# Two-layer cross-attention decoder with routed feed-forward blocks

A Trainium2 kernel in raw Bass, and a series of changes to it. Each change is traced through the code, then its result is given.

Each attention layer walks 32 groups of two 128-token tiles, and `step(g)` on every engine handles parts of groups g - 2 to g + 3, so the work is software-pipelined. TensorE projects and stacks queries and keys in `qk_ps`, writes scores to `scores`, transposes probabilities into `pT_ps` and forms the outputs. ScalarE copies PSUM out and takes the exponentials, VectorE adds the bias, takes row maxima and subtracts some of them, and GpSimd normalises the input and does the other layer-0 subtractions in `mem.probs`. Semaphores carry every cross-engine order; both layers share them, and `Turn.times` gives thresholds that go on counting from layer 0 into layer 1. The feed-forward blocks walk 16 groups of four tiles, with routing weights and operands split into high and low float32r parts.

## The inputs

The reference program's inputs, by name, type and shape:

~~~text
x: float32 [128, 64, 128]
ctx_1024: float32 [128, 64, 128]
L0_xattn_wq: float32 [128, 128]
L0_xattn_wk: float32 [128, 128]
L0_xattn_wv: float32 [128, 128]
L0_xattn_wo: float32 [128, 128]
L0_xattn_rel_bias: float32 [32, 16]
L0_ffn_gate_w: float32 [15, 128]
L0_ffn_fc1_w: float32 [15, 256, 128]
L0_ffn_fc1_b: float32 [15, 256]
L0_ffn_geglu_mult: float32 [15, 128]
L0_ffn_fc2_w: float32 [15, 128, 128]
L0_ffn_fc2_b: float32 [15, 128]
L0_ffn_s_fc1_w: float32 [512, 128]
L0_ffn_s_fc1_b: float32 [512]
L0_ffn_s_geglu_mult: float32 [256]
L0_ffn_s_fc2_w: float32 [128, 256]
L0_ffn_s_fc2_b: float32 [128]
L1_xattn_wq: float32 [16, 128, 8]
L1_xattn_bq: float32 [16, 8]
L1_xattn_wk: float32 [16, 128, 8]
L1_xattn_bk: float32 [16, 8]
L1_xattn_wv: float32 [16, 128, 8]
L1_xattn_bv: float32 [16, 8]
L1_xattn_wo: float32 [128, 128]
L1_xattn_bo: float32 [128]
L1_ffn_gate_w: float32 [16, 128]
L1_ffn_w_gate_up: float32 [16, 128, 128]
L1_ffn_w_down: float32 [16, 64, 128]
L1_ffn_shared_w_gate: float32 [352, 128]
L1_ffn_shared_w_up: float32 [352, 128]
L1_ffn_shared_w_down: float32 [128, 352]
L1_ffn_shared_gate_w: float32 [1, 128]
~~~

## The kernel

This version passes the check below. Parts that the changes do not touch are left out, as marked.

~~~python
import math
from contextlib import ExitStack
import numpy as np
import concourse.bass as bass
from concourse import mybir
ALU = mybir.AluOpType
ACT = mybir.ActivationFunctionType
AX = mybir.AxisListType
F32 = mybir.dt.float32
F32R = mybir.dt.float32r
U32 = mybir.dt.uint32
P = 128
B, S, D = 128, 64, 128
H, DH = 16, 8
HQ, HJ = 4, 4
NC = 4
TOK = B * S
TILES = TOK // P
HP = H // 2
AT = 2
AN = AT * P
AG = TILES // AT
FT = 4
FN = FT * P
FG = TILES // FT
NE = 16
ROWS = 64
EPS = 1e-5
NB = (17, 11)
NCOMB = (15, 11)
TOPK = (3, 2)
LOGITS = (15, 17)
EXPERTS = (15, 16)
NBUCKET = 32
def add(k, n):
    return k + n if n else k
def at_least(engine, sem, value):
    if isinstance(value, int) and value <= 0:
        return
    engine.wait_ge(sem, value)
def stand_alone(engine, mem):
    engine.sem_inc(mem.tick, 1)
class Turn:
    def __init__(self, k, u):
        self.k, self.u = k, u
    def __add__(self, n):
        v = self.u + n
        return Turn(add(self.k, v // 2), v % 2)
    def times(self, per, extra=0):
        return add(self.k * (2 * per), per * self.u + extra)
    def loads(self, per):
        return add(self.k * (16 * per), 16 * per)
# ... lines 53 to 61 left out
class Memory:
    def __init__(self, nc, ctx):
        def sb(name, shape, dt=F32):
            return ctx.enter_context(nc.sbuf_tensor(name, shape, dt))
# ... lines 66 to 107 left out
        def ps(name, banks):
            return ctx.enter_context(nc.psum_tensor(name, [P, banks * 512], F32))
        self.banks = [ps(f"bank{i}", n) for i, n in enumerate((2, 2, 1, 1, 1, 1))]
def constants(nc, mem, dram, sem):
    loaded, bias_summed, bias_ready, zeroed, values_set = (
        sem[n] for n in ("const_loaded", "bias_summed", "bias_ready", "zeroed", "values_set"))
    BIAS_FIRST = 40
    def sync(sp):
        sp.dma_start(mem.rel[:], dram["rel_bias"]).then_inc(loaded, 16)
        sp.dma_start(mem.buckets[:], dram["buckets"]).then_inc(loaded, 16)
        sp.dma_start(mem.ident[:], dram["ident"]).then_inc(loaded, 16)
        sp.dma_start(mem.iota[:], dram["iota"]).then_inc(loaded, 16)
    def tensor(pe, part):
        pe.wait_ge(loaded, 64)
        keys = range(BIAS_FIRST) if part == 0 else range(BIAS_FIRST, S)
        for s in keys:
            for b in range(2):
# ... lines 125 to 127 left out
    def scalar(act):
        act.wait_ge(bias_summed, 2)
        nc.scalar.copy(mem.bias[:].rearrange("p (h s) -> p h s", h=H),
                       mem.banks[0][:, :].rearrange("p (s h) -> p h s", h=H)).then_inc(bias_ready, 1)
    def gpsimd(pool):
        nc.gpsimd.memset(mem.minus_half[:], -0.5).then_inc(zeroed, 1)
        nc.gpsimd.memset(mem.kst[:].bitcast(F32), 0.0).then_inc(zeroed, 1)
        nc.gpsimd.memset(mem.qst[:].bitcast(F32), 0.0).then_inc(zeroed, 1)
        pool.wait_ge(zeroed, 1)
# ... lines 137 to 144 left out
def attention(nc, sem, once, mem, dram, layer, x_dram, out_dram, x_ready, beside):
    BASE = layer * (AG // 2)
    w_loaded, w_scaled = sem("w_loaded"), sem("w_scaled")
    x_loaded, ctx_loaded, res_loaded, stored = ([sem(f"{n}{u}") for u in range(2)] for n in
                                                ("x_loaded", "ctx_loaded", "res_loaded", "stored"))
    k_spread = [sem(f"k_spread{u}") for u in range(2)]
    stack_ready, stacked, k_staged, q_placed = sem("stack_ready"), sem("stacked"), sem("k_staged"), sem("q_placed")
    stats, ln_scale, ln_chain, xn_ready = sem("stats"), sem("ln_scale"), sem("ln_chain"), sem("xn_ready")
    tr_done, xcT_ready = sem("tr_done"), sem("xcT_ready")
    qk_done, qk_hi, qk_lo = sem("qk_done"), sem("qk_hi"), sem("qk_lo")
    v_done, v_ready = sem("v_done"), sem("v_ready")
    scores_done, scores_read, max_ready, shifted = sem("scores_done"), sem("scores_read"), sem("max_ready"), sem("shifted")
    exp_done, shifted_beside = sem("exp_done"), sem("shifted_beside")
    pT_done, pT_ready, pv_done, o_ready = sem("pT_done"), sem("pT_ready"), sem("pv_done"), sem("o_ready")
    oT_back, rden_ready, normed, oT_done, oT_ready = sem("o_back"), sem("rden"), sem("normed"), sem("oT_done"), sem("oT_ready")
    y_done, res_biased, added = sem("y_done"), sem("res_biased"), sem("added")
    scores, pT_ps, o_ps, tp_v, qk_ps, tail = mem.banks
    WEIGHTS = (5, 5 + 8)[layer]
    xt = x_dram.rearrange("(g t p) d -> p g t d", t=AT, p=P)
    ct = dram["ctx"].rearrange("(g t p) d -> p g t d", t=AT, p=P)
    ot = out_dram.rearrange("(g t p) d -> p g t d", t=AT, p=P)
    def group_of(ap, turn):
        g = turn.times(1, -layer * AG)
        if isinstance(g, int):
            return ap[:, g, :, :]
        return ap[:, bass.ds(g, 1), :, :].rearrange("p a t d -> p (a t) d")
    def exists(turn):
        return not isinstance(turn.k, int) or 0 <= turn.times(1, -2 * BASE) < AG
    def run_steps(engine, step, name, part):
        if part == 0:
            step(Turn(BASE, 0) + -3)
            step(Turn(BASE, 0) + -2)
            beside(name, engine, -2)
            return
        for n in range(-1, 2):
            step(Turn(BASE, 0) + n)
            beside(name, engine, n)
        with engine.Fori(BASE + 1, BASE + AG // 2 - 2) as k:
            step(Turn(k, 0))
            step(Turn(k, 1))
        for n in range(AG - 4, AG + 2):
            step(Turn(BASE, 0) + n)
            beside(name, engine, n)
    def opening(turn):
        return layer == 0 and isinstance(turn.k, int) and turn.times(1) == 0
    def sync(sp, part):
        def load_x(h):
            at_least(sp, xn_ready, h.times(1, -1))
            stand_alone(sp, mem)
            sp.dma_start(mem.x[:, h.u], group_of(xt, h)).then_inc(x_loaded[h.u], 16)
        def load_ctx(h):
            at_least(sp, tr_done, h.times(1, -1))
            stand_alone(sp, mem)
            sp.dma_start(mem.ctx[:, h.u], group_of(ct, h)).then_inc(ctx_loaded[h.u], 16)
        def load_res(h):
            at_least(sp, added, h.times(1, -1))
            stand_alone(sp, mem)
            sp.dma_start(mem.xres[:, h.u], group_of(xt, h)).then_inc(res_loaded[h.u], 16)
# ... lines 203 to 213 left out
        def store(h):
            at_least(sp, added, h.times(1, 1))
            stand_alone(sp, mem)
            sp.dma_start(group_of(ot, h), mem.xnew[:, h.u]).then_inc(stored[h.u], 16)
        def load_weights():
            for n, t in (("wq", mem.wq), ("wk", mem.wk), ("wv", mem.wv), ("wo", mem.wo)):
                sp.dma_start(t[:], dram[f"{n}{layer}"]).then_inc(w_loaded, 16)
            if layer:
                sp.dma_start(mem.bqk[:], dram["bqk"]).then_inc(w_loaded, 16)
                sp.dma_start(mem.bv[:], dram["bv"].to_broadcast([P, D])).then_inc(w_loaded, 16)
                sp.dma_start(mem.bo[:], dram["bo"].to_broadcast([P, D])).then_inc(w_loaded, 16)
            sp.dma_start(mem.stage[:, 0:4 * HJ * P], dram["stack"]).then_inc(w_loaded, 16)
        if part == 0 and layer:
            for s, v in x_ready["first"]:
# ... lines 228 to 233 left out
        def step(g):
            if exists(g + 3):
                load_x(g + 3)
                load_ctx(g + 3)
            if exists(g + 1):
                spread_keys(g + 1)
            if exists(g + -2):
                store(g + -2)
            if exists(g):
                load_res(g)
        run_steps(sp, step, "sync", part)
    def tensor(pe, part):
        def transposes(h):
            at_least(pe, xn_ready, h.times(1, 1))
            at_least(pe, ctx_loaded[h.u], h.loads(1))
            at_least(pe, v_ready, h.times(1))
            for t in range(AT):
                nc.tensor.transpose(tp_v[:, t * P:(t + 1) * P], mem.xn[:, h.u, t, :], mem.ident[:])
            for t in range(AT):
                last = nc.tensor.transpose(tp_v[:, AN + t * P:AN + (t + 1) * P], mem.ctx[:, h.u, t, :], mem.ident[:])
            last.then_inc(tr_done, 1)
        def project_qk(h):
            at_least(pe, xcT_ready, h.times(1, 1))
            at_least(pe, q_placed, h.times(2))
            nc.tensor.matmul(qk_ps[:, 0:AN], mem.wq[:], mem.xcT[:, 0:AN], start=True, stop=True)
            nc.tensor.matmul(qk_ps[:, AN:2 * AN], mem.wk[:], mem.xcT[:, AN:2 * AN], start=True, stop=True)\
                .then_inc(qk_done, 1)
        def stack(h, n):
            if n == 0:
                at_least(pe, qk_hi, h.times(1, 1))
                at_least(pe, qk_lo, h.times(1, 1))
            elif n < 3:
                at_least(pe, k_staged, h.times(2, n))
            else:
                at_least(pe, q_placed, h.times(2, 1))
            i = 1 - n // 2
            for jj in range(2):
                out = qk_ps[:, jj * AN:(jj + 1) * AN]
                for part in range(2):
                    last = nc.tensor.matmul(out, mem.stack[:, i, part, 2 * (n % 2) + jj, :],
                                            mem.qk[:, part, i * AN:(i + 1) * AN], start=(part == 0), stop=(part == 1))
            last.then_inc(stacked, 1)
        def project_v(h):
            at_least(pe, xcT_ready, h.times(1, 1))
            for b in range(2 * AT):
                for h2 in range(2):
                    last = nc.tensor.matmul(tp_v[h2 * S:(h2 + 1) * S, b * 64:(b + 1) * 64],
                                            mem.xcT[:, AN + b * S:AN + (b + 1) * S],
                                            mem.wv[:, h2 * 64:(h2 + 1) * 64], start=True, stop=True)
            last.then_inc(v_done, 1)
        def score(g, t):
            if opening(g):
                pe.wait_ge(once["bias_ready"], 1)
            at_least(pe, q_placed, g.times(2, 2))
            at_least(pe, k_spread[g.u], g.loads(HQ))
            for half in range(2):
                at_least(pe, shifted if layer else scores_read, g.times(2 * AT, 2 * t - 1 + half - layer * AG))
                for j in range(half * HJ // 2, (half + 1) * HJ // 2):
                    for b in range(2):
                        last = nc.tensor.matmul(scores[:, j * 256:(j + 1) * 256], mem.qst[:, g.u, j * AT + t, b, :],
                                                mem.kst[:, g.u, :, j, t * P + b * S:t * P + (b + 1) * S],
                                                start=(b == 0), stop=(b == 1))
                last.then_inc(scores_done, 1)
        def transpose_probs(g, t):
            at_least(pe, exp_done, g.times(AT, t + 1))
            for half in range(2):
                at_least(pe, pT_ready, g.times(2 * AT, 2 * t - 1 + half))
                for i in range(4):
                    hp = 4 * half + i
                    last = nc.tensor.transpose(pT_ps[:, hp * P:(hp + 1) * P],
                                               mem.probs[:, t, hp * P:(hp + 1) * P], mem.ident[:])
                last.then_inc(pT_done, 1)
        def values(g, t):
            at_least(pe, pT_ready, g.times(2 * AT, 2 * t + 2))
            at_least(pe, v_ready, g.times(1, 1))
            if t == 0:
                at_least(pe, o_ready, g.times(1))
            for hp in range(HP):
                col = t * 256 + (hp // 4) * P
                for b in range(2):
                    last = nc.tensor.matmul(o_ps[32 * (hp % 4):32 * (hp % 4) + 32, col + b * S:col + (b + 1) * S],
                                            mem.vst[:, g.u, (2 * t + b) * HP + hp, :],
                                            mem.probsT[:, hp // 4, (hp % 4) * P + b * S:(hp % 4) * P + (b + 1) * S],
                                            start=True, stop=True)
            last.then_inc(pv_done, 1)
        def back_o(g):
            at_least(pe, o_ready, g.times(1, 1))
            at_least(pe, added, g.times(1))
            for i in range(2 * AT):
                last = nc.tensor.transpose(tail[:, i * P:(i + 1) * P], mem.o_sb[:, i * P:(i + 1) * P], mem.ident[:])
            last.then_inc(oT_back, 1)
        def transpose_o(g):
            at_least(pe, normed, g.times(1, 1))
            for t in range(AT):
                last = nc.tensor.transpose(tail[:, t * P:(t + 1) * P], mem.onorm[:, t * P:(t + 1) * P], mem.ident[:])
            last.then_inc(oT_done, 1)
        def project_o(g):
            at_least(pe, oT_ready, g.times(1, 1))
            for t in range(AT):
                last = nc.tensor.matmul(tail[:, AN + t * P:AN + (t + 1) * P], mem.oT[:, t * P:(t + 1) * P],
                                        mem.wo[:], start=True, stop=True)
            last.then_inc(y_done, 1)
# ... lines 336 to 340 left out
        def step(g):
            if exists(g + 1):
                project_qk(g + 1)
            if exists(g):
                score(g, 0)
            if exists(g + -2):
                transpose_o(g + -2)
            if exists(g + -1):
                transpose_probs(g + -1, 1)
            if exists(g + 1):
                stack(g + 1, 0)
            if exists(g + -2):
                project_o(g + -2)
            if exists(g + 1):
                project_v(g + 1)
                stack(g + 1, 1)
            if exists(g + -1):
                values(g + -1, 1)
            if exists(g + 1):
                stack(g + 1, 2)
            if exists(g):
                score(g, 1)
            if exists(g):
                transpose_probs(g, 0)
            if exists(g + 1):
                stack(g + 1, 3)
            if exists(g + 2):
                transposes(g + 2)
            if exists(g + -1):
                back_o(g + -1)
            if exists(g):
                values(g, 0)
        run_steps(pe, step, "tensor", part)
    def scalar(act, part):
        def copy_xcT(h):
            at_least(act, tr_done, h.times(1, 1))
            at_least(act, v_done, h.times(1))
            nc.scalar.copy(mem.xcT[:], tp_v[:]).then_inc(xcT_ready, 1)
        def split_high(h):
            at_least(act, qk_done, h.times(1, 1))
            at_least(act, stacked, h.times(4))
            if layer:
                nc.scalar.activation(mem.qk[:, 0, 0:AN], qk_ps[:, 0:AN], ACT.Identity, bias=mem.bqk[:, 0:1])
                nc.scalar.activation(mem.qk[:, 0, AN:2 * AN], qk_ps[:, AN:2 * AN], ACT.Identity,
                                     bias=mem.bqk[:, 1:2]).then_inc(qk_hi, 1)
            else:
                nc.scalar.copy(mem.qk[:, 0, :], qk_ps[:]).then_inc(qk_hi, 1)
        def stage_keys(h, n):
            at_least(act, stacked, h.times(4, n + 1))
            p = h + -1
            if n == 0 and not (isinstance(p.k, int) and p.k < 0):
                at_least(act, k_spread[p.u], p.loads(HQ))
            nc.scalar.copy(mem.kstage[:, 2 * n:2 * n + 2, :].rearrange("p j t -> p (j t)"), qk_ps[:]).then_inc(k_staged, 1)
        def exponentials(g, t):
            if layer:
                at_least(act, shifted, g.times(2 * AT, 2 * t + 2 - AG))
            else:
                at_least(act, shifted, g.times(2 * AT - 1, 2 * t + 1))
                if t == 0:
                    at_least(act, shifted_beside, g.times(1, 1))
            nc.scalar.activation(mem.probs[:, t, :], mem.probs[:, t, :], ACT.Exp).then_inc(exp_done, 1)
        def copy_pT(g, t):
            at_least(act, pv_done, g.times(AT, t))
            for half in range(2):
                at_least(act, pT_done, g.times(2 * AT, 2 * t + half + 1))
                nc.scalar.copy(mem.probsT[:, half, :], pT_ps[:, half * 512:(half + 1) * 512]).then_inc(pT_ready, 1)
        def copy_o(g):
            at_least(act, pv_done, g.times(AT, AT))
            at_least(act, oT_back, g.times(1))
            nc.scalar.copy(mem.o_sb[:], o_ps[:]).then_inc(o_ready, 1)
        def copy_oT(g):
            at_least(act, oT_done, g.times(1, 1))
            at_least(act, y_done, g.times(1))
            nc.scalar.copy(mem.oT[:], tail[:, 0:AN]).then_inc(oT_ready, 1)
        if part:
            act.wait_ge(w_loaded, 16 * WEIGHTS)
            nc.scalar.copy(mem.stack.rearrange("p i c j m -> p (i c j m)"), mem.stage[:, 0:4 * HJ * P])\
                .then_inc(stack_ready, 1)
        def place_queries(h, n):
            if opening(h):
                act.wait_ge(once["zeroed"], 3)
            at_least(act, stacked, h.times(4, 3 + n))
            at_least(act, scores_done, h.times(2 * AT, -2 * AT))
            src = qk_ps[:].rearrange("p (m b s) -> p m b s", b=2, s=S)
            for b in range(2):
                last = nc.scalar.copy(mem.qst[:, h.u, 2 * AT * n:2 * AT * (n + 1), b, b * S:(b + 1) * S],
                                      src[:, :, b, :])
            last.then_inc(q_placed, 1)
        def step(g):
            if exists(g + 1):
                split_high(g + 1)
            if exists(g + -2):
                copy_oT(g + -2)
            if exists(g + -1):
                copy_pT(g + -1, 1)
            if exists(g + 1):
                stage_keys(g + 1, 0)
                stage_keys(g + 1, 1)
            if exists(g):
                exponentials(g, 0)
            if exists(g + 1):
                place_queries(g + 1, 0)
            if exists(g + -1):
                copy_o(g + -1)
            if exists(g):
                copy_pT(g, 0)
            if exists(g + 1):
                place_queries(g + 1, 1)
            if exists(g + 2):
                copy_xcT(g + 2)
            if exists(g):
                exponentials(g, 1)
        run_steps(act, step, "scalar", part)
    def vector(dve, part):
        def layer_norm_stats(h):
            at_least(dve, x_loaded[h.u], h.loads(1))
            at_least(dve, xn_ready, h.times(1))
            for t in range(AT):
                last = nc.vector.bn_stats(mem.st[:, t, :], mem.x[:, h.u, t, :])
            last.then_inc(ln_chain, 1)
            dve.wait_ge(ln_chain, h.times(1, 1))
            stand_alone(dve, mem)
            for t in range(AT):
                last = nc.vector.bn_aggr(mem.mv[:, t, :], mem.st[:, t, :])
            last.then_inc(stats, 1)
        def split_low(h):
            at_least(dve, qk_hi, h.times(1, 1))
            hi = mem.qk[:, 0, :].bitcast(F32)
            if layer:
                for i in range(2):
                    part = slice(i * AN, (i + 1) * AN)
                    last = nc.vector.scalar_tensor_tensor(mem.qk[:, 1, part], qk_ps[:, part], mem.bqk[:, i:i + 1],
                                                          hi[:, part], ALU.add, ALU.subtract)
            else:
                last = nc.vector.tensor_tensor(mem.qk[:, 1, :], qk_ps[:], hi, ALU.subtract)
            last.then_inc(qk_lo, 1)
        def halves(tile, half):
            return tile.rearrange("p (k h s) -> p k h s", k=2, s=S)[:, half]
        def add_bias(g, t, half):
            if opening(g):
                dve.wait_ge(once["bias_ready"], 1)
            at_least(dve, scores_done, g.times(2 * AT, 2 * t + half + 1))
            at_least(dve, pT_done, g.times(2 * AT, 2 * t - 2))
            cols = slice(half * 512, (half + 1) * 512)
            nc.vector.tensor_tensor(mem.probs[:, t, cols], scores[:, cols], mem.bias[:, cols], ALU.add)\
                .then_inc(scores_read, 1)
        def row_max(g, t, half):
            n = g.times(2 * AT, 2 * t + half + 1)
            if layer:
                at_least(dve, scores_done, n)
                at_least(dve, pT_done, g.times(2 * AT, 2 * t - 2))
                raw = halves(scores[:, :], half)
            else:
                dve.wait_ge(scores_read, n)
                raw = halves(mem.probs[:, t, :], half)
            nc.vector.tensor_reduce(mem.rowmax[:, t, half * H // 2:(half + 1) * H // 2], raw, AX.X, ALU.max)\
                .then_inc(max_ready, 1)
        def shift(g, t, half):
            dve.wait_ge(max_ready, g.times(2 * AT, 2 * t + half + 1))
            top = mem.rowmax[:, t, half * H // 2:(half + 1) * H // 2]
            raw = halves(scores[:, :] if layer else mem.probs[:, t, :], half)
            nc.vector.tensor_tensor(halves(mem.probs[:, t, :], half), raw, top.unsqueeze(2).to_broadcast([P, H // 2, S]),
                                    ALU.subtract).then_inc(shifted if layer else shifted_beside, 1)
        def place_values(h):
            at_least(dve, v_done, h.times(1, 1))
            at_least(dve, pv_done, h.times(AT, -AT))
            for h2 in range(2):
                part = slice(h2 * S, (h2 + 1) * S)
                src = tp_v[part, 0:AN].rearrange("p (b n d) -> p b n d", b=2 * AT, n=HP)
                to = mem.vst[part, h.u, :, h2 * DH:(h2 + 1) * DH].rearrange("p (b n) d -> p b n d", b=2 * AT)
                if layer:
                    bias = mem.bv[part, h2 * 64:(h2 + 1) * 64].rearrange("p (n d) -> p n d", n=HP)
                    last = nc.vector.tensor_tensor(to, src, bias.unsqueeze(1).to_broadcast([S, 2 * AT, HP, DH]), ALU.add)
                else:
                    last = nc.vector.tensor_copy(to, src)
            last.then_inc(v_ready, 1)
        def divide(g):
# ... lines 518 to 522 left out
            nc.vector.tensor_tensor(mem.onorm[:].rearrange("p (n h d) -> p n h d", n=AT * HP, h=2),
                                    back[:, :, 0, :, :], mem.rden[:].unsqueeze(3).to_broadcast([P, AT * HP, 2, DH]),
                                    ALU.mult).then_inc(normed, 1)
        def add_residual(g):
            at_least(dve, y_done, g.times(1, 1))
            if layer:
                at_least(dve, res_biased, g.times(1, 1 - AG))
            else:
                at_least(dve, res_loaded[g.u], g.loads(1))
            p = g + -2
            if not (isinstance(p.k, int) and p.k < 0):
                at_least(dve, stored[p.u], p.loads(1))
            nc.vector.tensor_tensor(mem.xnew[:, g.u].rearrange("p t d -> p (t d)"), tail[:, AN:2 * AN],
                                    mem.xres[:, g.u].rearrange("p t d -> p (t d)"), ALU.add).then_inc(added, 1)
        if layer and part == 0:
            dve.wait_ge(w_loaded, 16 * WEIGHTS)
            nc.vector.tensor_scalar(mem.wq[:], mem.wq[:], float(DH) ** -0.5, None, ALU.mult).then_inc(w_scaled, 1)
            nc.vector.tensor_scalar(mem.bqk[:, 0:1], mem.bqk[:, 0:1], float(DH) ** -0.5, None, ALU.mult)\
                .then_inc(w_scaled, 1)
            dve.wait_ge(w_scaled, 2)
        def soften(g, t):
            for half in range(2):
                if not layer:
                    add_bias(g, t, half)
            for half in range(2):
                row_max(g, t, half)
            for half in range(2):
                if layer or (t, half) == (0, 1):
                    shift(g, t, half)
        def step(g):
            if exists(g + 2):
                layer_norm_stats(g + 2)
            if exists(g + 1):
                split_low(g + 1)
            if exists(g):
                soften(g, 0)
            if exists(g + 1):
                place_values(g + 1)
            if exists(g + -2):
                add_residual(g + -2)
            if exists(g):
                soften(g, 1)
            if exists(g + -1):
                divide(g + -1)
        run_steps(dve, step, "vector", part)
    def gpsimd(pool, part):
        def ln_scales(h):
            at_least(pool, stats, h.times(1, 1))
            at_least(pool, xn_ready, h.times(1))
            stand_alone(pool, mem)
            nc.gpsimd.tensor_scalar(mem.veps[:, 0:AT], mem.mv[:, 0:AT, 1], EPS, None, ALU.add).then_inc(pool_chain, 1)
            pool.wait_ge(pool_chain, h.times(1, 1))
            nc.gpsimd.tensor_tensor(mem.rstd[:, 0:AT], mem.veps[:, 0:AT], mem.minus_half[:, 0:AT], ALU.pow)\
                .then_inc(ln_scale, 1)
        def normalise(h):
# ... lines 578 to 581 left out
            for t in range(AT):
                last = nc.gpsimd.tensor_scalar(mem.xn[:, h.u, t, :], mem.x[:, h.u, t, :], mem.mv[:, t, 0:1],
                                               mem.rstd[:, t:t + 1], ALU.subtract, ALU.mult)
            last.then_inc(xn_ready, 1)
        def shift(g, t, half):
            at_least(pool, max_ready, g.times(2 * AT, 2 * t + half + 1))
            part = mem.probs[:, t, half * 512:(half + 1) * 512].rearrange("p (h s) -> p h s", s=S)
            top = mem.rowmax[:, t, half * H // 2:(half + 1) * H // 2]
            nc.gpsimd.tensor_tensor(part, part, top.unsqueeze(2).to_broadcast([P, H // 2, S]), ALU.subtract)\
                .then_inc(shifted, 1)
        def bias_residual(g):
            at_least(pool, res_loaded[g.u], g.loads(1))
            nc.gpsimd.tensor_tensor(mem.xres[:, g.u], mem.xres[:, g.u],
                                    mem.bo[:].unsqueeze(1).to_broadcast([P, AT, D]), ALU.add).then_inc(res_biased, 1)
        pool_chain = gp_chain
        if layer and part == 0:
            pool.wait_ge(w_loaded, 16 * WEIGHTS)
        def step(g):
            if exists(g + 2):
                ln_scales(g + 2)
                normalise(g + 2)
            if exists(g + -1) and layer:
                bias_residual(g + -1)
            if exists(g) and not layer:
                shift(g, 0, 0)
                shift(g, 1, 0)
                shift(g, 1, 1)
        run_steps(pool, step, "gpsimd", part)
    gp_chain = sem("pool_chain")
    done = {"all": [(stored[u], 16 * (BASE + AG // 2)) for u in range(2)],
            "first": [(stored[u], 16 * (BASE + 2)) for u in range(2)],
            "normalised": (xn_ready, 2 * BASE + AG)}
    return dict(sync=sync, tensor=tensor, scalar=scalar, vector=vector, gpsimd=gpsimd), done
def feed_forward(nc, ctx, mem, dram, layer, x_dram, out_dram, x_ready, beside):
    L = f"f{layer}_"
    def sem(name):
        return ctx.enter_context(nc.semaphore(L + name))
    def sb(name, shape, dt=F32):
        return mem_ff(name, shape, dt)
    def mem_ff(name, shape, dt):
        if name not in mem.ff:
            mem.ff[name] = mem.ctx_stack.enter_context(nc.sbuf_tensor("ff_" + name, shape, dt))
        return mem.ff[name]
    nb, ncomb, topk, nlog, nexp = NB[layer], NCOMB[layer], TOPK[layer], LOGITS[layer], EXPERTS[layer]
    act_fn = ACT.Silu if layer else ACT.Gelu
    biased = layer == 0
    w_staged, w_hi, w_lo, w_misc, w_mult, stage_scaled = (sem(n) for n in ("w_staged", "w_hi", "w_lo", "w_misc", "w_mult", "stage_scaled"))
    x_loaded, res_loaded, stored = ([sem(f"{n}{u}") for u in range(2)] for n in ("x_loaded", "res_loaded", "stored"))
    stats, ln_scale, ln_chain, pool_chain, xn_ready = (sem(n) for n in ("stats", "ln_scale", "ln_chain", "pool_chain", "xn_ready"))
    xT_done, xT_ready, x_hi, x_lo = (sem(n) for n in ("xT_done", "xT_ready", "x_hi", "x_lo"))
    logits_done, route, route_exp, route_gate = (sem(n) for n in ("logits_done", "route", "route_exp", "route_gate"))
    comb_ready, combT_done, combT_ready = (sem(n) for n in ("comb_ready", "combT_done", "combT_ready"))
    gate_done, up_done, comb_done, act_done = (sem(n) for n in ("gate_done", "up_done", "comb_done", "act_done"))
    hidden, hidden_scaled, h_hi, h_lo, down_done = (sem(n) for n in ("hidden", "hidden_scaled", "h_hi", "h_lo", "down_done"))
    y_ready, y_back, added = (sem(n) for n in ("y_ready", "y_back", "added"))
    x = sb("x", [P, 2, FT, D])
    xres = sb("xres", [P, 2, FT, D])
    xnew = sb("xnew", [P, 2, FT, D])
    xn = sb("xn", [P, FT, D])
    def xT_of(h):
        return mem.xcT if isinstance(h.k, int) and h.times(1) == 0 else mem.o_sb
    def router_bank(h):
        return y1 if isinstance(h.k, int) and h.times(1) == 0 else tail
    xTh = sb("xTh", [P, 2, FN], F32R)
    xTl = sb("xTl", [P, 2, FN], F32R)
    combT = sb("combT", [ROWS, 2, FN], F32R)
    activated = mem.probs[:, 0, :].rearrange("p (n t) -> p n t", n=2)
    hid = mem.probs[:, 1, :].rearrange("p (n t) -> p n t", n=2)
    product, yT = (mem.probsT[:, 0, :], mem.xcT[:]), mem.probsT[:, 1, :]
    hh_hl = [sb("hh", [P, 2, FN], F32R), sb("hl", [P, 2, FN], F32R)]
# ... lines 652 to 672 left out
    def group_of(ap, turn):
        g = turn.times(1)
        if isinstance(g, int):
            return ap[:, g, :, :]
        return ap[:, bass.ds(g, 1), :, :].rearrange("p a t d -> p (a t) d")
    def has_comb(b):
        return b < ncomb
    def two_ahead(g):
        return not (isinstance(g.k, int) and 2 * g.k + g.u + 2 >= FG)
    def slots(engine, per_slot):
        def step(g, first, last):
            for b in range(nb):
                per_slot(g, b, first, last)
        run_groups(engine, FG, step)
    def before(g, b, n):
        return (g, b - n) if b >= n else (g + -1, b - n + nb)
    def count(g, b, extra=0):
        return g.times(nb, b + extra)
    LAG = 3
    def buffer_free(engine, g, b):
        at_least(engine, down_done, count(g, b, 1 - (LAG if b >= nb % LAG else nb % LAG)))
    last_turn = Turn(FG // 2 - 1, 1)
    z = Turn(0, 0)
    SLOT_X, SLOT_LOGITS, SLOT_SHIFT, SLOT_EXP, SLOT_Y, SLOT_WEIGHTS, SLOT_COMB = 0, 1, 2, 3, 6, 5, min(nb - 1, 12)
    SLOT_STATS, SLOT_NORMALISE = ((3, 8), (12, 14))[nb > 12]
    ROUTE = ["largest", "shift", "sum_and_top", "inverse_and_places", "scale", "sum_of_top", "guard", "inverse_of_top",
# ... lines 699 to 702 left out
    STEPS = len(ROUTE) - 1
    SHIFTED = ROUTE.index("shift") + 1
    def sync(sp, at=None):
        def load(h):
            at_least(sp, xn_ready, h.times(1, -1))
            stand_alone(sp, mem)
            sp.dma_start(x[:, h.u], group_of(xt, h)).then_inc(x_loaded[h.u], 16)
        def load_res(h):
            at_least(sp, added, h.times(1, -1))
            stand_alone(sp, mem)
            sp.dma_start(xres[:, h.u], group_of(xt, h)).then_inc(res_loaded[h.u], 16)
        def store(h):
            at_least(sp, added, h.times(1, 1))
            stand_alone(sp, mem)
            sp.dma_start(group_of(ot, h), xnew[:, h.u]).then_inc(stored[h.u], 16)
# ... lines 718 to 744 left out
        def step(g, first, last):
            if last:
                beside("sync", sp)
            if two_ahead(g):
                load(g + 2)
            load_res(g)
            if not first:
                store(g + -1)
        run_groups(sp, FG, step)
        store(last_turn)
    def tensor(pe, at=None):
        def three(out, w, cols, hi, lo, start, stop):
            nc.tensor.matmul(out, w[0][:, cols, :], hi, start=start, stop=False)
            nc.tensor.matmul(out, w[0][:, cols, :], lo, start=False, stop=False)
            return nc.tensor.matmul(out, w[1][:, cols, :], hi, start=False, stop=stop)
# ... lines 760 to 768 left out
        def router_weights(g, b):
            if b == 0:
                at_least(pe, combT_ready, g.times(1, 1))
            at_least(pe, hidden, count(g, b))
            nc.tensor.matmul(comb_ps[:, :], mem.sel[:, b, :], combT[:, g.u], start=True, stop=True)\
                .then_inc(comb_done, 1)
# ... lines 775 to 785 left out
        def back_y(g):
            at_least(pe, y_ready, g.times(1, 1))
            at_least(pe, route, g.times(STEPS, 2 * STEPS + SHIFTED))
            for t in range(FT):
                last = nc.tensor.transpose(tail[:, t * P:(t + 1) * P], yT[:, t * P:(t + 1) * P], mem.ident[:])
            last.then_inc(y_back, 1)
        def back_last_but_one(g):
            at_least(pe, y_ready, g.times(1, 1))
            for t in range(FT):
                last = nc.tensor.transpose(tail[:, t * P:(t + 1) * P], yT[:, t * P:(t + 1) * P], mem.ident[:])
            last.then_inc(y_back, 1)
# ... lines 797 to 818 left out
        if at is not None:
            if at == AG - 1:
                transpose_x(z)
            if at == AG:
                pe.wait_ge(w_misc, 16 * (3 if biased else 1))
                logits(z)
            return
# ... lines 826 to 855 left out
    def scalar(act, at=None):
# ... lines 857 to 865 left out
        def high(g, b):
            n = (b + g.u) % 2
            at_least(act, hidden, count(g, b, 1))
            buffer_free(act, g, b)
            nc.scalar.copy(hh[b % LAG], hid[:, n]).then_inc(h_hi, 1)
        def copy_y(g):
            at_least(act, down_done, g.times(nb, nb))
            at_least(act, y_back, g.times(1))
            nc.scalar.copy(yT, y_ps[g.u][:, :]).then_inc(y_ready, 1)
        def copy_xT(h):
            at_least(act, xT_done, h.times(1, 1))
            at_least(act, logits_done, h.times(1))
            at_least(act, x_lo, h.times(1))
            nc.scalar.copy(xT_of(h)[:], router_bank(h)[:, :]).then_inc(xT_ready, 1)
        def high_x(h):
            act.wait_ge(xT_ready, h.times(1, 1))
            at_least(act, up_done, h.times(nb, -nb))
            nc.scalar.copy(xTh[:, h.u], xT_of(h)[:]).then_inc(x_hi, 1)
        def route_exponentials(h):
            at_least(act, route, h.times(STEPS, SHIFTED))
            nc.scalar.activation(pexp[:, :, 0:nexp], z17[:, :, 0:nexp], ACT.Exp).then_inc(route_exp, 1)
        def shared_gate(h):
            at_least(act, route, h.times(STEPS, SHIFTED))
            nc.scalar.activation(comb[:, :, NE:NE + 1], z17[:, :, NE:NE + 1], ACT.Tanh, scale=0.5)\
                .then_inc(route_gate, 1)
        def copy_combT(h):
            at_least(act, combT_done, h.times(1, 1))
            at_least(act, down_done, h.times(nb, 1 - 2 * nb))
            at_least(act, comb_done, h.times(ncomb, -ncomb))
            nc.scalar.copy(combT[:, h.u], router_bank(h)[0:ROWS, :]).then_inc(combT_ready, 1)
        def high_weights(i):
            act.wait_ge(w_staged, 16 * (i + 1 + (i == 3 and biased)))
            if i == 2 and biased:
                act.wait_ge(stage_scaled, 1)
            if i < 3:
                w = (mem.wg, mem.wu, mem.wd)[i]
                nc.scalar.copy(w[0][:, 0:nb, :].rearrange("p b f -> p (b f)"), mem.stage[:, 0:nb * P]).then_inc(w_hi, 1)
                return
            if biased:
# ... lines 905 to 940 left out
    def vector(dve, at=None):
# ... lines 942 to 963 left out
            def rows(column, width):
                return column.to_broadcast([P, FT, width])
# ... lines 966 to 1025 left out
        def multiply(g, b, last):
# ... lines 1027 to 1030 left out
            if has_comb(b):
                if biased:
                    nc.vector.scalar_tensor_tensor(product[n], up_ps[n], mem.bgu[:, 1, b:b + 1], activated[:, n],
                                                   ALU.add, ALU.mult).then_inc(hidden_scaled, 1)
                else:
                    nc.vector.tensor_tensor(product[n], up_ps[n], activated[:, n], ALU.mult)\
# ... lines 1037 to 1042 left out
            else:
                nc.vector.scalar_tensor_tensor(hid[:, n], up_ps[n], mem.bgu[:, 1, b:b + 1], activated[:, n],
                                               ALU.add, ALU.mult).then_inc(hidden, 1)
        def router_steps(g, b, place):
            if b == SLOT_SHIFT:
# ... lines 1048 to 1051 left out
        def add_residual(g):
# ... lines 1053 to 1057 left out
            nc.vector.tensor_tensor(xnew[:, g.u].rearrange("p t d -> p (t d)"), tail[:, :],
                                    xres[:, g.u].rearrange("p t d -> p (t d)"), ALU.add).then_inc(added, 1)
        def constant_columns():
            nc.vector.memset(comb[:], 0.0).then_inc(w_mult, 1)
# ... lines 1062 to 1114 left out
    def gpsimd(pool, at=None):
        def ln_scales(h):
            at_least(pool, stats, h.times(1, 1))
            at_least(pool, xn_ready, h.times(1))
            stand_alone(pool, mem)
            nc.gpsimd.tensor_scalar(mem.veps[:], mem.mv[:, :, 1], EPS, None, ALU.add).then_inc(pool_chain, 1)
            pool.wait_ge(pool_chain, h.times(1, 1))
            nc.gpsimd.tensor_tensor(mem.rstd[:], mem.veps[:], mem.minus_half[:], ALU.pow).then_inc(ln_scale, 1)
        def low_x(h):
            at_least(pool, x_hi, h.times(1, 1))
            nc.gpsimd.tensor_tensor(xTl[:, h.u], xT_of(h)[:], xTh.bitcast(F32)[:, h.u], ALU.subtract).then_inc(x_lo, 1)
        def low(g, b):
            n = (b + g.u) % 2
            at_least(pool, h_hi, count(g, b, 1))
            buffer_free(pool, g, b)
            nc.gpsimd.tensor_tensor(hl[b % LAG], hid[:, n], hh[b % LAG].bitcast(F32), ALU.subtract).then_inc(h_lo, 1)
        if at is not None:
            if at == AG - 3:
# ... lines 1133 to 1150 left out
def decoder_kernel(nc, dram, out):
    with ExitStack() as ctx:
        mem = Memory(nc, ctx)
        mem.ff, mem.ctx_stack = {}, ctx
        mem.tick = ctx.enter_context(nc.semaphore("tick"))
        once = {n: ctx.enter_context(nc.semaphore(n))
# ... lines 1157 to 1160 left out
        def shared(name):
            if name not in named:
                named[name] = ctx.enter_context(nc.semaphore("attn_" + name))
            return named[name]
# ... lines 1165 to 1171 left out
        def beside_second(name, engine, n):
            if n >= AG - 4:
                f1[name](engine, n)
        def before_second(name, engine):
            a1[name](engine, 0)
# ... lines 1177 to 1192 left out
        def _(sp):
            phases(sp, "sync")
            for s, v in out_ready["all"]:
                sp.wait_ge(s, v)
        @block.tensor
        def _(pe):
            phases(pe, "tensor")
        @block.scalar
        def _(act):
            phases(act, "scalar")
        @block.vector
        def _(dve):
            phases(dve, "vector")
        @block.gpsimd
        def _(pool):
            phases(pool, "gpsimd")
# ... lines 1209 to 1233 left out
def layout(inp):
    a = {k: np.asarray(v) for k, v in inp.items()}
    c = np.ascontiguousarray
    def qk_order(w):
        return c(w.reshape(-1, HJ, HQ, DH).transpose(0, 2, 3, 1).reshape(-1, D))
    def heads_last(w):
        return w.transpose(1, 0, 2).reshape(D, H * DH)
    def pairs_apart(w):
        return c(w.reshape(-1, HP, 2, DH).transpose(0, 2, 1, 3).reshape(-1, D))
# ... lines 1243 to 1250 left out
    F = 128
# ... lines 1252 to 1266 left out
    def filled(w):
        return np.concatenate([w, np.zeros((3 * P - w.shape[0], D), np.float32)])
# ... lines 1269 to 1275 left out
    t["iota"] = np.tile(np.arange(NE, dtype=np.float32), (P, 1))
# ... lines 1277 to 1280 left out
def kernel(**inputs):
# ... lines 1282 to 1285 left out
    for name, a in layout(inputs).items():
        arrays[f"in_{name}"] = a
        dram[name] = nc.dram_tensor(f"in_{name}", a.shape, mybir.dt.from_np(a.dtype), kind="ExternalInput").ap()
    for name, shape in (("x1", (TOK, D)), ("x2", (TOK, D)), ("x3", (TOK, D))):
        dram[name] = nc.dram_tensor(name, shape, F32, kind="Internal").ap()
    out = nc.dram_tensor("out", (TOK, D), F32, kind="ExternalOutput").ap()
# ... lines 1292 to 1295 left out
~~~

## The check

Each version is built for the chip and then run in the instruction-level simulator with its race detector on. The run must end, and the outputs must be finite and agree with the reference within bounds. A version can fail by a data race (a PSUM bank conflict among them), a semaphore race, a deadlock, NaN or inf, wrong values, a read of memory that it has not written, or a refusal by the build. The simulator fills memory that was never written with NaN and refuses most reads of bytes that still belong to an earlier tile.

## Change 1, to the kernel above

~~~diff
--- before.py
+++ after.py
@@ -347,11 +347,10 @@
                 transpose_o(g + -2)
             if exists(g + -1):
                 transpose_probs(g + -1, 1)
-            if exists(g + 1):
-                stack(g + 1, 0)
             if exists(g + -2):
                 project_o(g + -2)
             if exists(g + 1):
+                stack(g + 1, 0)
                 project_v(g + 1)
                 stack(g + 1, 1)
             if exists(g + -1):
@@ -360,10 +359,10 @@
                 stack(g + 1, 2)
             if exists(g):
                 score(g, 1)
+            if exists(g + 1):
+                stack(g + 1, 3)
             if exists(g):
                 transpose_probs(g, 0)
-            if exists(g + 1):
-                stack(g + 1, 3)
             if exists(g + 2):
                 transposes(g + 2)
             if exists(g + -1):
@@ -436,16 +435,18 @@
             if exists(g + 1):
                 stage_keys(g + 1, 0)
                 stage_keys(g + 1, 1)
-            if exists(g):
+            if exists(g) and layer:
                 exponentials(g, 0)
             if exists(g + 1):
                 place_queries(g + 1, 0)
+            if exists(g) and not layer:
+                exponentials(g, 0)
             if exists(g + -1):
                 copy_o(g + -1)
+            if exists(g + 1):
+                place_queries(g + 1, 1)
             if exists(g):
                 copy_pT(g, 0)
-            if exists(g + 1):
-                place_queries(g + 1, 1)
             if exists(g + 2):
                 copy_xcT(g + 2)
             if exists(g):
@@ -498,9 +499,9 @@
         def shift(g, t, half):
             dve.wait_ge(max_ready, g.times(2 * AT, 2 * t + half + 1))
             top = mem.rowmax[:, t, half * H // 2:(half + 1) * H // 2]
-            raw = halves(scores[:, :] if layer else mem.probs[:, t, :], half)
-            nc.vector.tensor_tensor(halves(mem.probs[:, t, :], half), raw, top.unsqueeze(2).to_broadcast([P, H // 2, S]),
-                                    ALU.subtract).then_inc(shifted if layer else shifted_beside, 1)
+            nc.vector.tensor_tensor(halves(mem.probs[:, t, :], half), halves((scores if layer else mem.probs[:, t, :])[:, :], half),
+                                    top.unsqueeze(2).to_broadcast([P, H // 2, S]), ALU.subtract)\
+                .then_inc(shifted if layer else shifted_beside, 1)
         def place_values(h):
             at_least(dve, v_done, h.times(1, 1))
             at_least(dve, pv_done, h.times(AT, -AT))
~~~

Several `stack`, `exponentials` and `place_queries` calls move within the tensor and scalar steps, and the source expression in the vector `shift` is written inline. Two things are to be checked: whether the new orders leave no cycle among `stacked`, `q_placed`, `exp_done` and `pT_done`, and whether the inline expression selects the same half of `scores` or `mem.probs` as `raw` did.

`stack(g + 1, 3)` waits for `q_placed` at `h.times(2, 1)`, from `place_queries(g + 1, 0)`. That call needs `stacked` at 4h + 3, from `stack(g + 1, 2)` ahead on the tensor queue, and `scores_done` of group g - 1. In layer 1 `exponentials(g, 0)` stands before it and needs two VectorE shifts, which follow from `score(g, 0)` and from `pT_done` at 4g - 2. In layer 0 the Exp follows it.

`place_queries(g + 1, 1)` needs `stacked` at 4h + 4, from `stack(g + 1, 3)`, now ahead of `transpose_probs(g, 0)`. That transpose needs `exp_done` at 2g + 1, issued on ScalarE before `place_queries(g + 1, 1)`, and `pT_ready` at 4g, from `copy_pT(g - 1, 1)`. `copy_pT(g, 0)` then needs `pT_done` from it. `project_o(g - 2)`, now ahead of `stack(g + 1, 0)`, needs `copy_oT(g - 2)`, which needs `transpose_o(g - 2)`. Every wait points backwards.

`(scores if layer else mem.probs[:, t, :])[:, :]` takes the whole two-dimensional view of the chosen buffer. `halves` then splits it with k=2 and selects `half`, 512 columns, exactly as for `raw`. Output and semaphore are unchanged.

Verdict: it passes the check.

Result: the version passed the check.

## Change 2, to the kernel above

~~~diff
--- before.py
+++ after.py
@@ -259,12 +259,12 @@
             nc.tensor.matmul(qk_ps[:, AN:2 * AN], mem.wk[:], mem.xcT[:, AN:2 * AN], start=True, stop=True)\
                 .then_inc(qk_done, 1)
         def stack(h, n):
-            if n == 0:
-                at_least(pe, qk_hi, h.times(1, 1))
-                at_least(pe, qk_lo, h.times(1, 1))
-            elif n < 3:
+            if n % 2 == 0:
+                at_least(pe, qk_hi, h.times(2, n // 2 + 1))
+                at_least(pe, qk_lo, h.times(2, n // 2 + 1))
+            if 0 < n < 3:
                 at_least(pe, k_staged, h.times(2, n))
-            else:
+            elif n == 3:
                 at_least(pe, q_placed, h.times(2, 1))
             i = 1 - n // 2
             for jj in range(2):
@@ -380,11 +380,12 @@
             at_least(act, qk_done, h.times(1, 1))
             at_least(act, stacked, h.times(4))
             if layer:
-                nc.scalar.activation(mem.qk[:, 0, 0:AN], qk_ps[:, 0:AN], ACT.Identity, bias=mem.bqk[:, 0:1])
-                nc.scalar.activation(mem.qk[:, 0, AN:2 * AN], qk_ps[:, AN:2 * AN], ACT.Identity,
-                                     bias=mem.bqk[:, 1:2]).then_inc(qk_hi, 1)
+                for i in (1, 0):
+                    part = slice(i * AN, (i + 1) * AN)
+                    nc.scalar.activation(mem.qk[:, 0, part], qk_ps[:, part], ACT.Identity, bias=mem.bqk[:, i:i + 1])\
+                        .then_inc(qk_hi, 1)
             else:
-                nc.scalar.copy(mem.qk[:, 0, :], qk_ps[:]).then_inc(qk_hi, 1)
+                nc.scalar.copy(mem.qk[:, 0, :], qk_ps[:]).then_inc(qk_hi, 2)
         def stage_keys(h, n):
             at_least(act, stacked, h.times(4, n + 1))
             p = h + -1
@@ -464,16 +465,16 @@
                 last = nc.vector.bn_aggr(mem.mv[:, t, :], mem.st[:, t, :])
             last.then_inc(stats, 1)
         def split_low(h):
-            at_least(dve, qk_hi, h.times(1, 1))
             hi = mem.qk[:, 0, :].bitcast(F32)
             if layer:
-                for i in range(2):
+                for n, i in enumerate((1, 0)):
                     part = slice(i * AN, (i + 1) * AN)
-                    last = nc.vector.scalar_tensor_tensor(mem.qk[:, 1, part], qk_ps[:, part], mem.bqk[:, i:i + 1],
-                                                          hi[:, part], ALU.add, ALU.subtract)
+                    at_least(dve, qk_hi, h.times(2, n + 1))
+                    nc.vector.scalar_tensor_tensor(mem.qk[:, 1, part], qk_ps[:, part], mem.bqk[:, i:i + 1],
+                                                   hi[:, part], ALU.add, ALU.subtract).then_inc(qk_lo, 1)
             else:
-                last = nc.vector.tensor_tensor(mem.qk[:, 1, :], qk_ps[:], hi, ALU.subtract)
-            last.then_inc(qk_lo, 1)
+                at_least(dve, qk_hi, h.times(2, 2))
+                nc.vector.tensor_tensor(mem.qk[:, 1, :], qk_ps[:], hi, ALU.subtract).then_inc(qk_lo, 2)
         def halves(tile, half):
             return tile.rearrange("p (k h s) -> p k h s", k=2, s=S)[:, half]
         def add_bias(g, t, half):
~~~

`qk_hi` and `qk_lo` now count two per group, layer 1 splits the key half before the query half, and `stack(h, 0)` waits for the first count alone. Two things are to be checked: whether `split_high` and `split_low` have read all columns of `qk_ps` that `stack(h, 0)` overwrites, and whether an increment of 2 by one compute instruction is accepted and counted as intended.

`stack(h, 0)` writes `qk_ps[:, jj * AN:(jj + 1) * AN]` for both `jj`, all 512 columns, after `qk_hi` and `qk_lo` reach 2h + 1. In layer 1 that count covers only the key half, columns 256 to 511, so the query columns may still be unread. This is a fault, but it needs `qk_lo`, which VectorE's key instruction raises when it completes.

In layer 0 one copy raises `qk_hi` by 2 and one subtract raises `qk_lo` by 2, which meets 2h + 1 and 2h + 2 together. 32 groups leave 64, so layer 1 opens at 65 and the counts balance.

What decides is that key instruction. In group 32 ScalarE's activation for i = 1 raises `qk_hi` to 65, and its next one, i = 0, reads `qk_ps[:, 0:256]`. VectorE waits for just 65 and reads `qk_ps[:, 256:512]` meanwhile. `qk_ps` is a single bank of 512 fp32 columns. The Trainium skill (PSUM — Partial Sum Buffer) counts two reads at disjoint columns of one bank and quadrant as a collision. Nothing orders these two, so `split_low` conflicts with `split_high`.

Verdict: it fails with a data race.

Result: the version failed with a data race.

~~~text
PsumBankConflict: PSUM bank conflict (core 0): DVE READ(bank4) and the earlier Activation READ(bank4) both use PSUM bank 6, partitions 0-31, and nothing orders them: the earlier instruction is Activation instruction #1147 and engine DVE is only synchronized with Activation instructions through #1146. Two engines may not access one 2048-byte PSUM bank within the same 32-partition quadrant at the same time, reads included and whether or not their bytes overlap (here partitions 0-127 on Activation and 0-127 on DVE): the bank is one single-ported RAM per partition and the hardware does not arbitrate. On trn2 the NEFF runs to completion and NRT reports TRAINIUM_NC_ERROR_TYPE_PSUM_COLLISION (NRT_EXEC_COMPLETED_WITH_ERR, code 1004), a colliding read can return corrupted data and a colliding Activation or DVE write is mostly dropped; measured for every pairing of a PE write, an Activation read or write and a DVE read or write in one block, clean across quadrants and across banks. Order the two with a semaphore wait, or put them on different banks. (neuron-cc's scheduler fences such pairs, in a pass concourse does not run; Tile serializes the accesses to each PSUM bank.)
[cut]
~~~

## Change 3, to the kernel above

~~~diff
--- before.py
+++ after.py
@@ -347,11 +347,10 @@
                 transpose_o(g + -2)
             if exists(g + -1):
                 transpose_probs(g + -1, 1)
-            if exists(g + 1):
-                stack(g + 1, 0)
             if exists(g + -2):
                 project_o(g + -2)
             if exists(g + 1):
+                stack(g + 1, 0)
                 project_v(g + 1)
                 stack(g + 1, 1)
             if exists(g + -1):
@@ -360,10 +359,10 @@
                 stack(g + 1, 2)
             if exists(g):
                 score(g, 1)
+            if exists(g + 1):
+                stack(g + 1, 3)
             if exists(g):
                 transpose_probs(g, 0)
-            if exists(g + 1):
-                stack(g + 1, 3)
             if exists(g + 2):
                 transposes(g + 2)
             if exists(g + -1):
@@ -442,10 +441,10 @@
                 place_queries(g + 1, 0)
             if exists(g + -1):
                 copy_o(g + -1)
+            if exists(g + 1):
+                place_queries(g + 1, 1)
             if exists(g):
                 copy_pT(g, 0)
-            if exists(g + 1):
-                place_queries(g + 1, 1)
             if exists(g + 2):
                 copy_xcT(g + 2)
             if exists(g):
~~~

`stack(g + 1, 0)` moves after `project_o(g + -2)`, `stack(g + 1, 3)` moves before `transpose_probs(g, 0)`, and `place_queries(g + 1, 1)` moves before `copy_pT(g, 0)`. Two things are to be checked: whether `place_queries(g + 1, 0)` can raise `q_placed` for `stack(g + 1, 3)` without `transpose_probs(g, 0)`, and whether `project_o(g + -2)` can finish without `stack(g + 1, 0)`.

`place_queries(g + 1, 0)` waits for `stacked` at 4h + 3, from `stack(g + 1, 2)`, and for `scores_done` at 4g, from group g - 1. Ahead of it on ScalarE stands `exponentials(g, 0)`. That Exp must finish before `transpose_probs(g, 0)`, because the transpose waits for `exp_done` at 2g + 1, which the Exp raises. Its shifts need `max_ready`, which follows from `score(g, 0)` and from `pT_done` at 4g - 2, both earlier on the tensor queue. So `q_placed` reaches 2h + 1 and `stack(g + 1, 3)` proceeds. `place_queries(g + 1, 1)` then gets `stacked` at 4h + 4 before `copy_pT(g, 0)`, and `copy_o(g - 1)` ahead of it needs only `values(g - 1, 1)` and an earlier `back_o`.

`project_o(g - 2)` waits for `oT_ready` at g - 1, from `copy_oT(g - 2)`. That copy needs `oT_done` from `transpose_o(g - 2)`, earlier in the same tensor step, and `y_done` at g - 2. Ahead of it on ScalarE, `split_high(g + 1)` needs `qk_done` from `project_qk(g + 1)` and `stacked` at 4(g + 1), all four stacks of group g. None involves `stack(g + 1, 0)`, and `tail` and `qk_ps` are different banks.

Verdict: it passes the check.

Result: the version passed the check.
